# A change to a kernel

A Trainium2 kernel in raw Bass. Each change is traced through the code before it is run; then its result is given, and at the end why.

## The inputs

The reference program's inputs, by name, type and shape:

~~~text
x: float32 [8, 128, 128]
ctx_768: float32 [8, 128, 96]
L0_attn_W_in: float32 [128, 684]
L0_attn_W_out: float32 [256, 128]
L0_attn_dt_bias: float32 [4]
L0_attn_D_param: float32 [4]
L0_attn_Bn_g: float32 [64]
L0_attn_Bn_b: float32 [64]
L0_attn_Cn_g: float32 [64]
L0_attn_Cn_b: float32 [64]
L0_xattn_w_q: float32 [128, 1024]
L0_xattn_w_kv: float32 [96, 2048]
L0_xattn_w_out: float32 [1024, 128]
L0_xattn_b_out: float32 [128]
L0_ffn_w1: float32 [8, 512, 128]
L0_ffn_w2: float32 [8, 128, 256]
L0_ffn_router_w: float32 [8, 128]
L1_attn_W_qkv: float32 [384, 128]
L1_attn_b_qkv: float32 [384]
L1_attn_W_out: float32 [128, 128]
L1_attn_b_out: float32 [128]
L1_xattn_Wq: float32 [128, 1024]
L1_xattn_Wk: float32 [96, 1024]
L1_xattn_Wv: float32 [96, 1024]
L1_xattn_Wo: float32 [1024, 128]
L1_xattn_bo: float32 [128]
L1_xattn_q_down: float32 [128, 32]
L1_xattn_q_up: float32 [32, 1024]
L1_xattn_q_alpha: float32 [1]
L1_xattn_k_down: float32 [96, 32]
L1_xattn_k_up: float32 [32, 1024]
L1_xattn_k_alpha: float32 [1]
L1_xattn_v_down: float32 [96, 32]
L1_xattn_v_up: float32 [32, 1024]
L1_xattn_v_alpha: float32 [1]
L1_xattn_o_down: float32 [1024, 32]
L1_xattn_o_up: float32 [32, 128]
L1_xattn_o_alpha: float32 [1]
L1_xattn_Wk_ipa: float32 [96, 1024]
L1_xattn_Wv_ipa: float32 [96, 1024]
L1_ffn_w_router: float32 [128, 8]
L1_ffn_w_gating: float32 [128, 8]
L1_ffn_w_gate: float32 [8, 128, 512]
L1_ffn_w_up: float32 [8, 128, 512]
L1_ffn_w_down: float32 [8, 512, 128]
~~~

## The kernel

This version passes the check below. Parts that the changes do not touch are left out, as marked.

~~~python
from contextlib import ExitStack
import numpy as np
import concourse.bass as bass
from concourse import mybir
F32 = mybir.dt.float32
BF16 = mybir.dt.bfloat16
F32R = mybir.dt.float32r
ALU = mybir.AluOpType
ACT = mybir.ActivationFunctionType
AX = mybir.AxisListType.X
P = 128
NB = 8
D = 128
DC = 96
EPS = 1e-5
# ... lines 16 to 26 left out
DI = 256
SH = 4
NS = 64
NA = 32
class Order:
    def __init__(self, eng, sem, i=0, per=0):
        self.eng, self.sem, self.i, self.per, self.n = eng, sem, i, per, 0
    def mark(self, ins):
        ins.then_inc(self.sem, 1)
        self.n += 1
        return self.n
    def wait(self, n=None):
        self.eng.wait_ge(self.sem, self.i * self.per + (self.n if n is None else n))
    def after(self, ins):
        self.mark(ins)
        self.wait()
    def close(self):
        assert self.n == self.per, f"the body has {self.n} ordered steps"
def bc(ap, shape):
    return ap.to_broadcast(list(shape))
class Program:
    def __init__(self, nc, ctx, early_ctx, cross0_ctx, a, out):
        self.nc, self.ctx, self.a, self.out = nc, ctx, a, out
        sb, self.sb = self.sbuf, self.sbuf
        self.bank = [ctx.enter_context(nc.psum_tensor(f"bank{n}", [P, 512], F32)) for n in range(8)]
        self.x = sb("x", [P, NB + 1, D])
        self.ctx_t = sb("ctx_t", [DC, NB + 1, P])
        self.ident = sb("ident", [P, P])
        self.ident_bf = sb("ident_bf", [P, P], BF16)
        self.sel = sb("sel", [P, NH, P], BF16)
        self.live_sems = []
        self.neg_half = sb("neg_half", [P, NB])
        self.zero = sb("zero", [P, 1])
# ... lines 60 to 72 left out
        self.ssm = {"w_in": early("ss_w_in", [P, 2 * DI + 2 * NS + 3 * SH + NA]), "gb": early("ss_gb", [P, 2, 2, NS]),
                    "dtb": early("ss_dtb", [P, SH]), "dpar": early("ss_dpar", [P, SH]), "w_out": early("ss_w_out", [P, 2, D])}
# ... lines 75 to 77 left out
    def wait_loads(self, eng, group):
        eng.wait_ge(self.in_sem[group], self.in_count[group])
    def sbuf(self, name, shape, dt=F32, ctx=None, side="left"):
        return (ctx or self.ctx).enter_context(self.nc.sbuf_tensor("sb_" + name, shape, dt, side=side))
    def sems(self, prefix, names):
        got = [self.nc.alloc_semaphore(name=f"{prefix}_{n}") for n in names.split()]
        self.live_sems += got
        return got
# ... lines 86 to 93 left out
def load_first_weights(pg, sp, fold0):
    a, ssm = pg.a, pg.ssm
# ... lines 96 to 101 left out
def load_later_weights(pg, sp):
    a, sw = pg.a, pg.self_w
    pg.load(sp, "w_out", pg.ssm["w_out"][:, :, :], a["L0_attn_W_out"].rearrange("(t p) d -> p t d", p=P))
    for c in range(1, NCH):
        pg.load(sp, "sel", pg.sel[32 * c:32 * c + 32, :, :], pg.sel[0:32, :, :])
# ... lines 107 to 109 left out
    pg.load(sp, "self", sw["bo"][:, :], a["L1_attn_b_out"].partition_broadcast(P))
    bqk = a["L1_attn_b_qkv"][0:2 * D].rearrange("(k t c w) -> c w k t", k=2, t=NH // NCH, c=NCH)
    with pg.nc.allow_non_contiguous_dma("biases of the queries and keys, one per partition"):
        for c in range(NCH):
# ... lines 114 to 146 stand in the diff
                                        fill=1.0, base=-part * NH, pattern=[[-1, NH], [0, P]],
                                        channel_multiplier=1).then_inc(const_done, 1)
        @block.vector
        def _(dve):
            dve.wait_ge(iota_done, 1)
# ... lines 152 to 166 stand in the diff
                act.wait_ge(ctx_tr, 4 * h + 4)
# ... lines 168 to 197 stand in the diff
    def __init__(self, pg, ctx):
        self.pg = pg
        (self.c_high_done, self.c_low_done, self.ones_done, self.wvt_ready, self.wvt_copied, self.g_ready, self.g_high_done,
         self.g_low_done, self.vo_ready, self.vo_read, self.vo_read_dve) = pg.sems("fo", (
            "c_high c_low ones_done wv_transposed wv_t_copied g_ready g_high g_low vo_ready vo_copied vo_copied_late"))
        sb = lambda n, s, dt=F32: pg.sbuf(f"c0_{n}", s, dt, ctx=ctx, side="right")
# ... lines 204 to 207 left out
        self.g_ps, self.vo_ps = pg.bank[6:8], pg.bank[0:6]
    def batches(self, t, h):
        return t[:, 4 * h:4 * h + 4, :].rearrange("c b k -> c (b k)")
    def scalar_context(self, h):
        self.pg.nc.scalar.copy(self.batches(self.c_high, h), self.pg.bank[h][0:DC, :]).then_inc(self.c_high_done, 1)
    def vector_context(self, dve, h):
        dve.wait_ge(self.c_high_done, h + 1)
        self.pg.nc.vector.tensor_tensor(self.batches(self.c_low, h), self.pg.bank[h][0:DC, :], self.batches(self.c_high, h),
                                        ALU.subtract).then_inc(self.c_low_done, 1)
# ... lines 217 to 219 left out
    def tensor_transposes(self, pe):
        self.pg.wait_loads(pe, "fold0")
        for t in range(NT):
            mm = self.pg.nc.tensor.transpose(self.g_ps[t // 4][:, (t % 4) * P:(t % 4) * P + DC], self.wv[:, t * P:(t + 1) * P],
                                             self.pg.ident[0:DC, 0:DC])
            if t % 4 == 3:
                mm.then_inc(self.wvt_ready, 1)
    def scalar_transposes(self, act):
        for k in range(2):
            act.wait_ge(self.wvt_ready, k + 1)
            self.pg.nc.scalar.copy(self.wv_t[:, 4 * k:4 * k + 4, :],
                                   self.g_ps[k][:, :].rearrange("p (t c) -> p t c", t=4)[:, :, 0:DC]).then_inc(self.wvt_copied, 1)
    def tensor_products(self, pe, k):
        pe.wait_ge(self.wvt_copied, 2)
        if k:
            pe.wait_ge(self.g_low_done, 2)
        for t in range(4 * k, 4 * k + 4):
            for g in range(2):
                rows = slice(64 * g, 64 * g + 64)
                mm = self.pg.nc.tensor.matmul(self.g_ps[g][0:DC, (t % 4) * P:(t % 4 + 1) * P], self.wv_t[rows, t, :],
                                              self.wo[rows, t, :], start=True, stop=True)
                if t % 4 == 3:
                    mm.then_inc(self.g_ready, 1)
    def product_bank(self, n):
        return self.g_ps[n % 2][0:DC, :].rearrange("c (h d) -> c h d", d=D)
    def scalar_products(self, act, k):
        for n in (2 * k, 2 * k + 1):
            act.wait_ge(self.g_ready, n + 1)
            self.pg.nc.scalar.copy(self.g_high[:, heads_of(n), :], self.product_bank(n)).then_inc(self.g_high_done, 1)
    def vector_products(self, dve, k):
        for n in (2 * k, 2 * k + 1):
            dve.wait_ge(self.g_high_done, n + 1)
            self.pg.nc.vector.tensor_tensor(self.g_low[:, heads_of(n), :], self.product_bank(n), self.g_high[:, heads_of(n), :],
                                            ALU.subtract).then_inc(self.g_low_done, 1)
    def tensor_values(self, pe, k):
        b, heads = k // 4, slice(4 * (k % 4), 4 * (k % 4) + 4)
        if k >= len(self.vo_ps):
            pe.wait_ge(self.vo_read, k - len(self.vo_ps) + 1)
        for i, (cp, gp) in enumerate(((self.c_low, self.g_high), (self.c_high, self.g_low), (self.c_high, self.g_high))):
            mm = self.pg.nc.tensor.matmul(self.vo_ps[k % len(self.vo_ps)][:, :], cp[:, b, :],
                                          gp[:, heads, :].rearrange("c h d -> c (h d)"), start=(i == 0), stop=(i == 2))
        mm.then_inc(self.vo_ready, 1)
    def scalar_values(self, act, k):
        act.wait_ge(self.vo_ready, k + 1)
        self.pg.nc.scalar.copy(self.pg.vo0[:, k // 4, 4 * (k % 4):4 * (k % 4) + 4, 0:D],
                               self.vo_ps[k % len(self.vo_ps)][:, :].rearrange("p (h d) -> p h d", d=D)).then_inc(self.vo_read, 1)
    def vector_values(self, dve, k):
        dve.wait_ge(self.vo_ready, k + 1)
        self.pg.nc.vector.tensor_copy(self.pg.vo0[:, k // 4, 4 * (k % 4):4 * (k % 4) + 4, 0:D],
                                      self.vo_ps[k % len(self.vo_ps)][:, :].rearrange("p (h d) -> p h d", d=D)).then_inc(self.vo_read_dve, 1)
class FoldLowRank:
    NI = NB * IPA
    def __init__(self, pg, ctx):
        self.pg, self.w = pg, pg.cross_w[1]
        self.alpha_scaled, self.ready, self.read, self.zeroed = pg.sems("fl", "alpha_scaled ready read zeroed")
        sb = lambda n, s: pg.sbuf(f"fl_{n}", s, ctx=ctx)
# ... lines 276 to 290 left out
        pg, w, nc = self.pg, self.w, self.pg.nc
# ... lines 292 to 312 left out
        pg, w, nc, u = self.pg, self.w, self.pg.nc, f"{c}{h}"
# ... lines 314 to 348 left out
    def scalar_image(self, act):
        act.wait_ge(self.ready, self.count["image"])
        act.wait_ge(self.zeroed, 2)
# ... lines 352 to 357 left out
    def scalar_product(self, act, c, h):
# ... lines 359 to 361 left out
        self.pg.nc.scalar.copy(self.half(c, h), self.bank(u)[0:rows, :]).then_inc(self.read, 1)
    def scalar_wq_t(self, act, h):
        u = f"wq_t{h}"
        act.wait_ge(self.ready, self.count[u])
        self.pg.nc.scalar.copy(self.wq_t[:, 4 * h:4 * h + 4, :].rearrange("p t d -> p (t d)"), self.bank(u)[:, :]).then_inc(self.read, 1)
    def gpsimd_zeros(self, pool):
        for t in self.img2:
            self.pg.nc.gpsimd.memset(t[:, :, :, :], 0.0).then_inc(self.zeroed, 1)
# ... lines 370 to 396 left out
def alibi_chunk(pg, c, done):
    for r in range(HPC):
        slope = -float(np.float32(2.0 ** (-8.0 * (NCH * r + c) / NH)))
# ... lines 400 to 419 stand in the diff
        bst = sb("bst", [P, NB, 2, 6])
        bmv = sb("bmv", [P, NB, 2, 2])
        bve = sb("bve", [P, 2 * NB])
        brs = sb("brs", [P, 2 * NB])
        half2 = sb("half2", [P, 2 * NB])
# ... lines 425 to 435 stand in the diff
        turns = sb("turns", [P, 2, NB * NA])
        rem = sb("rem", [P, 2, NB * NA])
        trig = room[:, 3 * 512:4 * 512].rearrange("p (k b n) -> p k b n", k=2, b=NB)
        r0 = sb("r0", [P, NB, NA])
        r1 = sb("r1", [P, NB, NA])
        r2 = sb("r2", [P, NB, NA])
        r3 = sb("r3", [P, NB, NA])
# ... lines 443 to 448 stand in the diff
            pg.wait_loads(sp, "w_in")
            load_later_weights(pg, sp)
        @block.gpsimd
        def _(pool):
            nc.gpsimd.memset(half2[:, :], -0.5).then_inc(masks0, 1)
# ... lines 454 to 461 stand in the diff
                nc.gpsimd.affine_select(out=m[:, :], in_=m[:, :], compare_op=op, fill=fill, base=base,
                                        pattern=[[step, P]], channel_multiplier=mul).then_inc(masks_done, 1)
            fold0.gpsimd_ones()
            pool.wait_ge(bc_var_ready, 1)
# ... lines 466 to 556 stand in the diff
            o.wait()
            for b in range(NB):
                for k in range(2):
                    o.mark(V.bn_aggr(bmv[:, b, k, :], bst[:, b, k, :]))
            o.wait()
            V.tensor_scalar(bve[:, :], bmv[:, :, :, 1].rearrange("p b k -> p (b k)"), EPS, None,
                            ALU.add).then_inc(bc_var_ready, 1)
            dve.wait_ge(sp_ln, 1)
            o.after(V.scalar_tensor_tensor(pu[:, :, :, :].rearrange("p b k h -> p (b k h)"), u[:, :, :, :].rearrange("p b k h -> p (b k h)"),
                                           0.0, lu[:, :, :, :].rearrange("p b k h -> p (b k h)"), ALU.max, ALU.add))
            dt = pu[:, :, 0, :]
            o.mark(V.tensor_scalar(au[:, :, 1, :], pu[:, :, 1, :], -1.0, -1e-4, ALU.mult, ALU.min))
            o.after(V.tensor_reduce(dtm[:, :, 0], dt, AX, ALU.add))
# ... lines 570 to 582 stand in the diff
            o.wait()
            o.after(V.tensor_scalar(turns[:, :, :], turns[:, :, :], MAGIC, None, ALU.add))
            o.after(V.tensor_scalar(turns[:, :, :], turns[:, :, :], -MAGIC, None, ALU.add))
            for k in range(2):
                o.mark(V.scalar_tensor_tensor(rem[:, k, :], turns[:, k, :], -HI, ph, ALU.mult, ALU.add))
            o.wait()
            o.after(V.scalar_tensor_tensor(rem[:, :, :].rearrange("p k n -> p (k n)"), turns[:, :, :].rearrange("p k n -> p (k n)"),
                                           -(TP - HI), rem[:, :, :].rearrange("p k n -> p (k n)"), ALU.mult, ALU.add))
# ... lines 591 to 596 stand in the diff
            o.after(V.tensor_tensor(bn[:, :, :, :], bn[:, :, :, :],
                                    bc(brs[:, :].rearrange("p (b k) -> p b k", b=NB).unsqueeze(3), [P, NB, 2, NS]), ALU.mult))
# ... lines 599 to 604 stand in the diff
                ev = bn[:, :, k, 0:NS:2]
                od = bn[:, :, k, 1:NS:2]
                o.mark(V.tensor_tensor(r0[:, :, :], ev, cos, ALU.mult))
                o.mark(V.tensor_tensor(r1[:, :, :], od, sin, ALU.mult))
                o.mark(V.tensor_tensor(r2[:, :, :], ev, sin, ALU.mult))
                o.after(V.tensor_tensor(r3[:, :, :], od, cos, ALU.mult))
                o.mark(V.tensor_tensor(br[:, :, k, 0:NS:2], r0[:, :, :], r1[:, :, :], ALU.subtract))
# ... lines 612 to 624 stand in the diff
    w_out = pg.ssm["w_out"]
    with ExitStack() as ctx:
        low_rank_weights(pg, ctx)
        fold = FoldLowRank(pg, ctx)
        (bc_in, rl_in, bct_ready, bct_copied, cb_ready, lg_ready, cbm_done, e_done, g_done, xs_done, own_done, y_ready,
         summed, y_done, yt_ready, yt_copied, o_ready, x_done) = pg.sems("sm", (
            "bc_in rl_in bct_ready bct_copied cb_ready decay_sum_ready cb_masked decay_done mix_ready xs_done own_done y_ready "
            "summed y_done yt_ready yt_copied out_ready x_done"))
        two = lambda n, s: [pg.sbuf(f"sm_{n}{p}", s, ctx=ctx) for p in range(2)]
        bcs, bct = two("bcs", [P, 3 * NS]), two("bct", [NS, 2, P])
# ... lines 635 to 641 left out
        def _(sp):
# ... lines 643 to 645 left out
        def _(pool):
            for n in range(NB):
# ... lines 648 to 651 left out
                nc.gpsimd.tensor_copy(bcs[n % 2][:, 0:2 * NS], br[:, n].rearrange("p k n -> p (k n)")).then_inc(bc_in, 1)
                nc.gpsimd.tensor_copy(bcs[n % 2][:, 2 * NS:], br[:, n, 0, :]).then_inc(bc_in, 1)
        @block.tensor
        def _(pe):
            def transpose_bc(n, p):
                pe.wait_ge(bc_in, 2 * n + 2)
                for k in range(2):
                    nc.tensor.transpose(bc_ps[p][:, k * P:(k + 1) * P], bcs[p][:, k * NS:k * NS + P],
                                        pg.ident[:, :]).then_inc(bct_ready, 1)
            def sum_decays(n, p):
                pe.wait_ge(rl_in, SH * (n + 1))
# ... lines 663 to 701 left out
        def _(act):
            def copy_bct(n, p):
                act.wait_ge(bct_ready, 2 * n + 2)
                nc.scalar.copy(bct[p][:, :, :].rearrange("n k l -> n (k l)"), bc_ps[p][0:NS, 0:2 * P]).then_inc(bct_copied, 1)
            def exp(n, p):
                act.wait_ge(lg_ready, n + 1)
                nc.scalar.activation(e[p][:, :, :].rearrange("p h l -> p (h l)"), lg_ps[p][:, :], ACT.Exp).then_inc(e_done, 1)
            def triangle_decays(n, p):
                if n >= 2:
                    act.wait_ge(lg_ready, n - 1)
                for h in range(SH):
                    nc.scalar.mul(rl[p][:, h, :], upper[:, :], logd[:, n, h:h + 1]).then_inc(rl_in, 1)
# ... lines 714 to 720 left out
            def turn(j, p, ahead, nxt):
# ... lines 722 to 725 left out
                nc.scalar.copy(yt[p][:, :, :].rearrange("p t l -> p (t l)"), y_ps[p][:, DI:2 * DI]).then_inc(yt_copied, 1)
# ... lines 727 to 733 left out
        def _(dve):
            V = nc.vector
            def weigh_x(n, p):
                xn = zx[:, n, DI:2 * DI].rearrange("p (h n) -> p h n", h=SH)
                V.tensor_tensor(xs[p][:, :, :], xn, bc(past[:, n].unsqueeze(2), [P, SH, NS]), ALU.mult).then_inc(xs_done, 1)
                V.tensor_tensor(t1[p][:, :, :], xn, bc(now[:, n].unsqueeze(2), [P, SH, NS]), ALU.mult).then_inc(own_done, 1)
            def mask_bc(n, p):
                dve.wait_ge(cb_ready, n + 1)
                V.tensor_tensor(cbm[p][:, :], bc_ps[p][:, 256:384], strict[:, :], ALU.mult).then_inc(cbm_done, 1)
            def mix(n, p):
                dve.wait_ge(e_done, n + 1)
                dve.wait_ge(cbm_done, n + 1)
                V.tensor_tensor(g[p][:, :, :], e[p][:, :, :], bc(cbm[p][:, :].unsqueeze(1), [P, SH, P]), ALU.mult).then_inc(g_done, 1)
# ... lines 747 to 751 left out
            def turn(j, p, ahead, nxt):
# ... lines 753 to 755 left out
                V.tensor_tensor(t, y_ps[p][:, 0:DI], t, ALU.add).then_inc(summed, 1)
                dve.wait_ge(summed, j + 1)
                V.tensor_tensor(y[p][:, :], t, zx[:, j, 0:DI], ALU.mult).then_inc(y_done, 1)
# ... lines 759 to 769 left out
    sb = lambda n, s: pg.sbuf(f"c1_{n}", s)
    w = {n: sb(n, [P if n in "qo" else DC, INNER]) for n in "qkvo"}
    w["o"] = w["o"][:, :].rearrange("p (t d) -> p t d", t=NT)
    w["bias"] = sb("bias", [P, D])
# ... lines 774 to 796 left out
    w, sb = pg.cross_w[1], lambda n, s: pg.sbuf(n, s, ctx=ctx)
# ... lines 798 to 811 left out
def cross_attention(pg, layer, side, ffn):
# ... lines 813 to 815 left out
    with ExitStack() as ctx:
        (split_ready, var_ready, rstd_ready, norm_order, xn_ready, proj_ready, proj_read, wvt_ready, wvt_copied, g_ready,
         g_high_done, g_low_done, c_high_done, c_low_done, ones_done, s_ready, s_read, nm_ready, st_ready, exp_done, av_ready,
         rinv_done, o_done, img_out_added, half_done, sum_order, x_done, last_sum) = pg.sems(f"ca{layer}", (
# ... lines 820 to 822 left out
        if layer:
            (img_ready, img_max, img_order, img_shifted, img_exp, p2_ready) = pg.sems("ca1_image", (
                "scores_ready max_done order shifted exp_done p_ready"))
        sb = lambda n, s, dt=F32: pg.sbuf(f"ca{layer}_{n}", s, dt, ctx=ctx, side=side)
        some = lambda k, n, s, dt=F32: [sb(f"{n}{p}", s, dt) for p in range(k)]
        st, mv, ve, rs = sb("st", [P, NB, 6]), sb("mv", [P, NB, 2]), sb("ve", [P, NB]), sb("rs", [P, NB])
        xn, xt = some(2, "xn", [P, D]), some(2, "xt", [P, P])
# ... lines 830 to 875 left out
        before = {u: max([count[v] for v in uses[:i] if bank_of(v) == bank_of(u)], default=0) for i, u in enumerate(uses)}
        block = ctx.enter_context(nc.Block())
        @block.sync
        def _(sp):
# ... lines 880 to 886 left out
        def _(pool):
# ... lines 888 to 928 left out
                nc.gpsimd.tensor_tensor(total[:, 0, :], total[:, 0, :], w["bias"][:, :], ALU.add).then_inc(sum_order, 1)
# ... lines 930 to 938 left out
                    nc.gpsimd.tensor_tensor(pg.x[:, LAST, :], pg.x[:, LAST, :], w["bias"][:, :], ALU.add).then_inc(last_sum, 1)
# ... lines 940 to 951 left out
        def _(pe):
# ... lines 953 to 1145 left out
        def _(act):
# ... lines 1147 to 1237 left out
        def _(dve):
# ... lines 1239 to 1379 left out
        self.pg, self.w = pg, pg.cross_w[1]
# ... lines 1381 to 1389 left out
    def tensor_values(self, pe):
        pe.wait_ge(self.qk_copied, 1)
        for t in range(NT):
            mm = self.pg.nc.tensor.matmul(self.ps[:, t * 64:(t + 1) * 64], self.w["o"][:, t, :],
                                          self.w["img2"][0][:, t, :, :].rearrange("p g n -> p (g n)"), start=True, stop=True)
        mm.then_inc(self.vw_ready, 1)
    def tensor_transposes(self, pe, half):
        pe.wait_ge(self.vw_copied, 1)
        if half:
            pe.wait_ge(self.vt_copied, 1)
        for b in range(4 * half, 4 * half + 4):
            mm = self.pg.nc.tensor.transpose(self.vt_ps[0:NH * IPA, (b % 4) * P:(b % 4 + 1) * P],
                                             self.vwb[:, b, :, :].rearrange("p h k -> p (h k)"), self.pg.ident[:, :])
        mm.then_inc(self.vt_ready, 1)
# ... lines 1404 to 1407 left out
    def scalar_values(self, act):
        act.wait_ge(self.vw_ready, 1)
        self.pg.nc.scalar.copy(self.vwb[:, :, :, :], self.ps[:, :].rearrange("p (h b k) -> p b h k", h=NH, b=NB)).then_inc(self.vw_copied, 1)
    def scalar_transposes(self, act, half):
        act.wait_ge(self.vt_ready, half + 1)
        self.pg.nc.scalar.copy(self.w["vw"][:, 4 * half:4 * half + 4, :].rearrange("n b d -> n (b d)"),
                               self.vt_ps[0:NH * IPA, :]).then_inc(self.vt_copied, 1)
def self_attention(pg):
# ... lines 1416 to 1420 left out
    with ExitStack() as ctx:
# ... lines 1422 to 1429 left out
        sb = lambda n, s, dt=F32: pg.sbuf(f"sa_{n}", s, dt, ctx=ctx, side="right")
# ... lines 1431 to 1434 left out
        st, mv, ve, rs = sb("st", [P, NB, 6]), sb("mv", [P, NB, 2]), sb("ve", [P, NB]), sb("rs", [P, NB])
        xn, xt = some(2, "xn", [P, D]), some(2, "xt", [P, P])
# ... lines 1437 to 1451 left out
        def _(pool):
# ... lines 1453 to 1471 left out
        def _(pe):
# ... lines 1473 to 1620 left out
        def _(act):
# ... lines 1622 to 1678 left out
        def _(dve):
# ... lines 1680 to 1776 left out
class FeedForward:
    EARLY = NB - 2
    def __init__(self, pg, layer, ctx, side):
        self.pg, self.layer = pg, layer
# ... lines 1781 to 1793 left out
        sb = lambda n, s, dt=F32: pg.sbuf(f"ff{layer}_{n}", s, dt, ctx=ctx, side=side)
        two = lambda n, s, dt=F32: [sb(f"{n}{p}", s, dt) for p in range(2)]
        self.st, self.mv, self.ve, self.rs = sb("st", [P, NB, 6]), sb("mv", [P, NB, 2]), sb("ve", [P, NB]), sb("rs", [P, NB])
        self.xn, self.xt = two("xn", [P, D]), sb("xt", [P, NB, P])
# ... lines 1798 to 1805 left out
    def sync_load(self, sp, e):
        a, p = self.pg.a, e % 2
        w_in = (self.w_in_even, self.w_in_odd)[p]
# ... lines 1809 to 1828 left out
        V = self.pg.nc.vector
# ... lines 1830 to 1886 left out
        sb = lambda n, s, dt=F32: self.pg.sbuf(f"ff{layer}_{n}", s, dt, ctx=ctx, side=side)
        self.high, self.low = self.high + [sb("high1", [P, 2, F], F32R)], self.low + [sb("low1", [P, 2, F], F32R)]
        self.cw = sb("cw", [P, NE, NB])
        self.lg, self.mx, self.sm, self.pr = (sb("lg", [P, NB, K, NE]), sb("mx", [P, NB, K]), sb("sm", [P, NB, K]),
                                              sb("pr", [P, NB, K, NE]))
# ... lines 1892 to 1896 left out
        bank = self.pg.bank
# ... lines 1898 to 1901 left out
    def weights_low(self, eng, compute, n):
# ... lines 1903 to 1907 left out
        else:
            compute.tensor_tensor(self.low[p][:, :, :].rearrange("p g f -> p (g f)"), self.wt_ps[0][:, 0:2 * F],
                                  self.high[p][:, :, :].rearrange("p g f -> p (g f)"), ALU.subtract).then_inc(self.w_low, 1)
# ... lines 1911 to 1936 left out
    def tensor(self, pe, last_sum):
        pg, layer, nc, K, FT, EARLY, BK = self.pg, self.layer, self.pg.nc, self.K, self.FT, self.EARLY, self.BK
        PER, TB, F = 2 * FT, HALF // P, FT * P
        xt, xs, w_router, down, high, low, h = self.xt, self.xs, self.w_router, self.down, self.high, self.low, self.h
# ... lines 1941 to 1943 left out
        down_copied, lg_read, lg_ready, late_copied, xt_copied, low_ready = (
# ... lines 1945 to 1994 left out
        if not layer:
            pe.wait_ge(late_copied, 1)
            nc.tensor.transpose(self.router_ps, self.w_nat[:, :], pg.ident[0:NE, 0:NE]).then_inc(self.router_t_ready, 1)
# ... lines 1998 to 2021 left out
    def scalar(self, act):
        pg, layer, nc, K, FT, EARLY, BK = self.pg, self.layer, self.pg.nc, self.K, self.FT, self.EARLY, self.BK
# ... lines 2024 to 2029 left out
        def weights_high(e):
            p = e % 2
            if layer:
# ... lines 2033 to 2035 left out
                nc.scalar.copy(high[p][:, :, :], self.gate_up[p][:, :, :]).then_inc(w_high, 1)
            else:
# ... lines 2038 to 2040 left out
                nc.scalar.copy(high[p][:, :, :].rearrange("p g f -> p (g f)"), wt_ps[0][:, 0:2 * F]).then_inc(w_high, 1)
                act.wait_ge(wt_ready, 2 * e)
                nc.scalar.copy(down[p][:, :, :].rearrange("p t d -> p (t d)"), wt_ps[1][:, 0:F]).then_inc(down_copied, 1)
# ... lines 2044 to 2058 left out
        if not layer:
            act.wait_ge(self.router_t_ready, 1)
            nc.scalar.copy(self.w_router[:, :], self.router_ps).then_inc(self.router_t_copied, 1)
# ... lines 2062 to 2066 left out
        nc.scalar.activation(lg[:, :, :, :], lg[:, :, :, :], ACT.Exp).then_inc(e_done, 1)
# ... lines 2068 to 2072 left out
    def vector(self, dve):
        pg, layer, nc, K, FT, EARLY, BK = self.pg, self.layer, self.pg.nc, self.K, self.FT, self.EARLY, self.BK
        PER, TB, F = 2 * FT, HALF // P, FT * P
        s, h, cw, lg, mx, sm, pr, rank, gt, eq, lower = (self.s, self.h, self.cw, self.lg, self.mx, self.sm, self.pr, self.rank,
# ... lines 2077 to 2080 left out
        order_sem = self.order_sem
        o, V = Order(dve, order_sem), nc.vector
        cw_be = cw[:, :, :].rearrange("p e b -> p b e")
        def router_shift():
# ... lines 2085 to 2090 left out
            V.tensor_tensor(lg[:, :, :, :], lg[:, :, :, :], bc(mx[:, :, :].unsqueeze(3), [P, NB, K, NE]),
                            ALU.subtract).then_inc(sub_done, 1)
# ... lines 2093 to 2121 left out
        def add(e, n):
# ... lines 2123 to 2125 left out
            for b in range(TB):
                ins = V.scalar_tensor_tensor(pg.x[:, n * TB + b, :], y_ps[n][:, b * D:(b + 1) * D],
# ... lines 2128 to 2145 left out
def store(pg):
    nc = pg.nc
    with ExitStack() as ctx:
        out_done, = pg.sems("st", "out_done")
        block = ctx.enter_context(nc.Block())
        @block.sync
        def _(sp):
            sp.dma_start(pg.out.rearrange("b l d -> l b d"), pg.x[:, 0:NB, :]).then_inc(out_done, 16)
            sp.wait_ge(out_done, 16)
def decoder(nc, a, out):
    with ExitStack() as ctx:
        early_ctx, cross0_ctx = ExitStack(), ExitStack()
# ... lines 2158 to 2165 stand in the diff
        early_ctx.close()
        pg.recycle_sems()
        with ExitStack() as ffn_ctx:
            cross_attention(pg, 0, "right", FeedForward(pg, 0, ffn_ctx, "left"))
# ... lines 2170 to 2201 left out
~~~

## The check

Each version is built for the chip and then run in the instruction-level simulator with its race detector on. The run must end, and the outputs must be finite and agree with the reference within bounds. A version can fail by a data race, a semaphore race, a deadlock, NaN or inf, wrong values, a read of memory that it has not written, or a refusal by the build. The simulator fills memory that was never written with NaN and refuses most reads of bytes that still belong to an earlier tile.

## Change 1, to the kernel above

~~~diff
--- before.py
+++ after.py
@@ -114,33 +114,41 @@
             for k in range(2):
                 pg.load(sp, "self", sw["bqk"][32 * c:32 * c + D // NH, k, :], bqk[c][:, k, :])
     load_cross1_weights(pg, sp)
-def setup(pg, fold0):
+def setup(pg, fold0, norm):
     nc, a = pg.nc, pg.a
     with ExitStack() as ctx:
-        x_in, ctx_in, zeroed, bias_zeroed, const_done, ctx_tr, ctx_cp, iota_done, dist_done = pg.sems(
-            "su", "x_in ctx_in zeroed bias_zeroed const_done ctx_transposed ctx_copied iota_done dist_done")
+        (x_in, x_in_late, ctx_in, zeroed, bias_zeroed, const_done, half_done, ctx_tr, ctx_cp, iota_done, dist_done, order_sem, var_ready,
+         rstd_ready, xn_ready) = pg.sems("su", (
+            "x_in x_in_late ctx_in zeroed bias_zeroed const_done half_done ctx_transposed ctx_copied iota_done dist_done order var_ready "
+            "rstd_ready xn_ready"))
+        st, mv, ve, rs, xn = norm
         ctx_sb = pg.sbuf("ctx_sb", [P, NB, DC], ctx=ctx)
         block = ctx.enter_context(nc.Block())
         @block.sync
         def _(sp):
+            for h in range(2):
+                sp.dma_start(pg.x[:, 4 * h:4 * h + 4, :], a["x"].rearrange("b l d -> l b d")[:, 4 * h:4 * h + 4, :]).then_inc((x_in, x_in_late)[h], 16)
             sp.dma_start(ctx_sb[:, :, :], a["ctx_768"].rearrange("b k c -> k b c")).then_inc(ctx_in, 16)
-            sp.dma_start(pg.x[:, 0:NB, :], a["x"].rearrange("b l d -> l b d")).then_inc(x_in, 16)
             load_first_weights(pg, sp, fold0)
-            sp.wait_ge(x_in, 16)
+            sp.wait_ge(x_in_late, 16)
         @block.gpsimd
         def _(pool):
+            nc.gpsimd.memset(pg.neg_half[:, :], -0.5).then_inc(half_done, 1)
             nc.gpsimd.iota(pg.dist_i[:, :], pattern=[[-1, P]], base=0, channel_multiplier=1).then_inc(iota_done, 1)
-            for t in (pg.ident[:, :], pg.ident_bf[:, :], pg.sel[0:32, :, :]):
+            for t in (pg.ident[:, :], pg.ident_bf[:, :]):
                 nc.gpsimd.memset(t, 0.0).then_inc(zeroed, 1)
             nc.gpsimd.memset(pg.self_w["bqk"][:, :, :], 0.0).then_inc(bias_zeroed, 1)
-            nc.gpsimd.memset(pg.neg_half[:, :], -0.5).then_inc(const_done, 1)
             nc.gpsimd.memset(pg.zero[:, :], 0.0).then_inc(const_done, 1)
             nc.gpsimd.memset(pg.x[:, NB, :], 0.0).then_inc(const_done, 1)
             nc.gpsimd.memset(pg.ctx_t[:, NB, :], 0.0).then_inc(const_done, 1)
-            pool.wait_ge(zeroed, 3)
+            pool.wait_ge(zeroed, 2)
             for t in (pg.ident, pg.ident_bf):
                 nc.gpsimd.affine_select(out=t[:, :], in_=t[:, :], compare_op=ALU.not_equal, fill=1.0,
                                         base=0, pattern=[[-1, P]], channel_multiplier=1).then_inc(const_done, 1)
+            pool.wait_ge(half_done, 1)
+            pool.wait_ge(var_ready, 1)
+            nc.gpsimd.tensor_tensor(rs[:, :], ve[:, :], pg.neg_half[:, :], ALU.pow).then_inc(rstd_ready, 1)
+            nc.gpsimd.memset(pg.sel[0:32, :, :], 0.0).then_inc(const_done, 1)
             for part in range(2):
                 pool.wait_ge(const_done, 6 + part)
                 nc.gpsimd.affine_select(out=pg.sel[0:32, :, :], in_=pg.sel[0:32, :, :], compare_op=ALU.not_equal,
@@ -152,15 +160,30 @@
             nc.vector.tensor_copy(pg.dist[:, :], pg.dist_i[:, :]).then_inc(dist_done, 1)
             dve.wait_ge(dist_done, 1)
             nc.vector.scalar_tensor_tensor(pg.dist[:, :], pg.dist[:, :], -1.0, pg.dist[:, :], ALU.mult, ALU.max).then_inc(dist_done, 1)
-            for h in range(2):
-                fold0.vector_context(dve, h)
+            o = Order(dve, order_sem)
+            for b in range(NB):
+                if b % 4 == 0:
+                    dve.wait_ge((x_in, x_in_late)[b // 4], 16)
+                o.mark(nc.vector.bn_stats(st[:, b, :], pg.x[:, b, :]))
+            for b in range(NB):
+                o.wait(b + 1)
+                o.mark(nc.vector.bn_aggr(mv[:, b, :], st[:, b, :]))
+            o.wait()
+            nc.vector.tensor_scalar(ve[:, :], mv[:, :, 1], EPS, None, ALU.add).then_inc(var_ready, 1)
+            dve.wait_ge(rstd_ready, 1)
+            for b in range(NB):
+                nc.vector.tensor_scalar(xn[:, b, :], pg.x[:, b, :], mv[:, b, 0:1], rs[:, b:b + 1],
+                                        ALU.subtract, ALU.mult).then_inc(xn_ready, 1)
         @block.tensor
         def _(pe):
-            pe.wait_ge(const_done, 6)
+            pe.wait_ge(const_done, 5)
             pe.wait_ge(ctx_in, 16)
             for b in range(NB):
                 nc.tensor.transpose(pg.bank[b // 4][0:DC, (b % 4) * P:(b % 4 + 1) * P], ctx_sb[:, b, :],
                                     pg.ident[:, :]).then_inc(ctx_tr, 1)
+            for b in range(NB):
+                pe.wait_ge(xn_ready, b + 1)
+                nc.tensor.transpose(pg.bank[2 + b // 4][:, (b % 4) * P:(b % 4 + 1) * P], xn[:, b, :], pg.ident[:, :])
         @block.scalar
         def _(act):
             for h in range(2):
@@ -168,30 +191,16 @@
                 nc.scalar.copy(pg.ctx_t[:, 4 * h:4 * h + 4, :].rearrange("c b k -> c (b k)"),
                                pg.bank[h][0:DC, :]).then_inc(ctx_cp, 1)
                 fold0.scalar_context(h)
-def norm_all(pg, dve, order, st, mv, ve, var_ready, rstd_ready, rs, xn, xn_ready):
-    nc = pg.nc
-    for b in range(NB):
-        order.mark(nc.vector.bn_stats(st[:, b, :], pg.x[:, b, :]))
-    for b in range(NB):
-        order.wait(b + 1)
-        order.mark(nc.vector.bn_aggr(mv[:, b, :], st[:, b, :]))
-    order.wait()
-    nc.vector.tensor_scalar(ve[:, :], mv[:, :, 1], EPS, None, ALU.add).then_inc(var_ready, 1)
-    dve.wait_ge(rstd_ready, 1)
-    for b in range(NB):
-        nc.vector.tensor_scalar(xn[:, b, :], pg.x[:, b, :], mv[:, b, 0:1], rs[:, b:b + 1],
-                                ALU.subtract, ALU.mult).then_inc(xn_ready, 1)
 def norm_all_buffers(pg, ctx, name):
-    return (pg.sbuf(f"{name}_st", [P, NB, 6], ctx=ctx), pg.sbuf(f"{name}_mv", [P, NB, 2], ctx=ctx),
-            pg.sbuf(f"{name}_ve", [P, NB], ctx=ctx), pg.sbuf(f"{name}_rs", [P, NB], ctx=ctx),
-            pg.sbuf(f"{name}_xn", [P, NB, D], ctx=ctx))
-def state_space(pg, ctx, fold0):
+    sb = lambda n, s: pg.sbuf(f"{name}_{n}", s, ctx=ctx, side="right")
+    return sb("st", [P, NB, 6]), sb("mv", [P, NB, 2]), sb("ve", [P, NB]), sb("rs", [P, NB]), sb("xn", [P, NB, D])
+def state_space(pg, ctx, fold0, xn):
     sb = lambda n, s: pg.sbuf(f"ss_{n}", s, ctx=ctx)
     zx, br = sb("zx", [P, NB, 2 * DI]), sb("br", [P, NB, 2, NS])
     logd, past, now = (sb(n, [P, NB, SH]) for n in ("logd", "past", "now"))
     upper, strict, after = (sb(n, [P, P]) for n in ("upper", "strict", "after"))
     ssm = zx, br, logd, past, now, upper, strict, after
-    state_space_project(pg, fold0, *ssm)
+    state_space_project(pg, fold0, xn, *ssm)
     return ssm
 class FoldOutputs:
     USES = 4 * NB
@@ -400,20 +409,19 @@
         pg.nc.gpsimd.tensor_scalar(pg.alibi_bf[:, c, r, :], pg.dist[:, :], slope, None, ALU.mult).then_inc(done, 1)
         if c % 2:
             pg.nc.gpsimd.tensor_scalar(pg.alibi[:, c // 2, r, :], pg.dist[:, :], slope, None, ALU.mult).then_inc(done, 1)
-def state_space_project(pg, fold0, zx, br, logd, past, now, upper, strict, after):
+def state_space_project(pg, fold0, xn, zx, br, logd, past, now, upper, strict, after):
     nc, a = pg.nc, pg.a
     NBC = 2 * NS + 3 * SH + NA
     AN = 2 * NS + 3 * SH
     with ExitStack() as ctx:
-        (var_ready, rstd_ready, xn_ready, xt_ready, xt_copied, zx_ready, small_ready, zx_copied,
-         small_copied, bc_var_ready, bc_rstd_ready, masks0, masks_done, order_sem, sp_in, sp_exp, sp_one, sp_ln, sg_done,
-         phase_in, phase_ready, trig_in, trig_done, adt_ready, dec_done, shift_in, shifted, silu_done) = pg.sems("sp", (
-            "var_ready rstd_ready xn_ready xt_ready xt_copied zx_ready small_ready zx_copied "
-            "small_copied bc_var_ready bc_rstd_ready masks_zeroed masks_done order softplus_in softplus_exp softplus_one "
-            "softplus_ln sigmoid_done phase_in phase_ready trig_in trig_done adt_ready decay_done shift_in shifted silu_done"))
+        (xt_copied, zx_ready, small_ready, zx_copied,
+         small_copied, bc_var_ready, bc_rstd_ready, masks0, masks_done, order_sem, sp_in, sp_exp, sp_ln, table_loaded,
+         phase_in, phase_ready, trig_in, trig_done, adt_ready, shift_in, shifted, silu_done) = pg.sems("sp", (
+            "xt_copied zx_ready small_ready zx_copied "
+            "small_copied bc_var_ready bc_rstd_ready masks_zeroed masks_done order softplus_in softplus_exp "
+            "softplus_ln table_loaded phase_in phase_ready trig_in trig_done adt_ready shift_in shifted silu_done"))
         sb = lambda n, s: pg.sbuf("sp_" + n, s, ctx=ctx)
         w_in, gb, dtb, dpar = (pg.ssm[n] for n in ("w_in", "gb", "dtb", "dpar"))
-        st, mv, ve, rs, xn = norm_all_buffers(pg, ctx, "sp")
         xt = sb("xt", [P, NB, P])
         room = pg.shared[:, :, :].rearrange("p c k -> p (c k)")
         sm = room[:, 0:NB * NBC].rearrange("p (b n) -> p b n", b=NB)
@@ -425,11 +433,10 @@
         bn = xn[:, :, :].rearrange("p b (k n) -> p b k n", k=2)
         shift = sb("shift", [P, P])
         u = sb("u", [P, NB, 2, SH])
-        au = sb("au", [P, NB, 2, SH])
-        eu = sb("eu", [P, NB, 2, SH])
+        au = sb("au", [P, NB, 3, SH])
+        eu = sb("eu", [P, NB, 3, SH])
         lu = sb("lu", [P, NB, 2, SH])
         pu = sb("pu", [P, NB, 2, SH])
-        tr = sb("tr", [P, NB, SH])
         te = sb("te", [P, NB, SH])
         dtm = sb("dtm", [P, NB, 1])
         ang = sb("ang", [P, NB, NA])
@@ -443,6 +450,8 @@
         sh_in = sb("sh_in", [P, 2, NB * SH])
         cb = sb("cb", [P, NB, NS])
         cbd = sb("cbd", [P, NB, 1])
+        small_ps = pg.bank[4], pg.bank[5], pg.bank[0], pg.bank[1]
+        LATE = 8
         block = ctx.enter_context(nc.Block())
         @block.sync
         def _(sp):
@@ -454,8 +463,6 @@
             for m in (upper, strict, after):
                 nc.gpsimd.memset(m[:, :], 1.0).then_inc(masks0, 1)
             nc.gpsimd.memset(shift[:, :], 0.0).then_inc(masks0, 1)
-            pool.wait_ge(var_ready, 1)
-            nc.gpsimd.tensor_tensor(rs[:, :], ve[:, :], pg.neg_half[:, :], ALU.pow).then_inc(rstd_ready, 1)
             pool.wait_ge(masks0, 5)
             for m, base, mul, step, op, fill in ((upper, 0, -1, 1, ALU.is_ge, 0.0), (strict, 0, -1, 1, ALU.is_gt, 0.0),
                                                  (after, -1, 1, -1, ALU.is_gt, 0.0), (shift, -1, 1, -1, ALU.not_equal, 1.0)):
@@ -466,91 +473,98 @@
             nc.gpsimd.tensor_tensor(brs[:, :], bve[:, :], half2[:, :], ALU.pow).then_inc(bc_rstd_ready, 1)
         @block.tensor
         def _(pe):
-            for b in range(NB):
-                pe.wait_ge(xn_ready, b + 1)
-                nc.tensor.transpose(pg.bank[b // 4][:, (b % 4) * P:(b % 4 + 1) * P], xn[:, b, :],
-                                    pg.ident[:, :]).then_inc(xt_ready, 1)
-            fold0.tensor_transposes(pe)
-            pg.wait_loads(pe, "w_in")
-            for b in range(NB):
+            def project_small(b):
                 pe.wait_ge(xt_copied, b // 4 + 1)
+                if b == 4:
+                    pe.wait_ge(fold0.c_low_done, 2)
+                mm = nc.tensor.matmul(small_ps[b // 2][:, (b % 2) * NBC:(b % 2 + 1) * NBC], xt[:, b, :], w_in[:, 2 * DI:],
+                                      start=True, stop=True)
+                if b % 2:
+                    mm.then_inc(small_ready, 1)
+            def project_zx(b):
+                pe.wait_ge(xt_copied, 2)
                 if b >= 2:
                     pe.wait_ge(zx_copied, b - 1)
                 nc.tensor.matmul(pg.bank[2 + b % 2][:, :], xt[:, b, :], w_in[:, 0:2 * DI],
                                  start=True, stop=True).then_inc(zx_ready, 1)
-                if b >= 2:
-                    pe.wait_ge(small_copied, b - 1)
-                nc.tensor.matmul(pg.bank[4 + b % 2][:, 0:NBC], xt[:, b, :], w_in[:, 2 * DI:],
-                                 start=True, stop=True).then_inc(small_ready, 1)
-                if b in (2, 5):
-                    fold0.tensor_products(pe, b // 3)
-            pe.wait_ge(fold0.c_low_done, 2)
+            fold0.tensor_transposes(pe)
+            pg.wait_loads(pe, "w_in")
+            for b in range(NB):
+                project_small(b)
+            project_zx(0)
+            project_zx(1)
+            fold0.tensor_products(pe, 0)
+            project_zx(2)
+            pe.wait_ge(masks_done, 4)
+            pe.wait_ge(phase_in, 1)
+            pe.wait_ge(small_copied, 4)
+            nc.tensor.matmul(pg.bank[4][:, 0:NB * NA], upper[:, :], ang[:, :, :].rearrange("p b n -> p (b n)"),
+                             start=True, stop=True).then_inc(phase_ready, 1)
+            project_zx(3)
+            project_zx(4)
+            fold0.tensor_products(pe, 1)
+            for b in range(5, NB):
+                project_zx(b)
+            pe.wait_ge(shift_in, 2)
             pe.wait_ge(fold0.g_low_done, 4)
-            for k in range(6):
+            nc.tensor.matmul(pg.bank[7][:, 0:2 * NB * SH], shift[:, :], sh_in[:, :, :].rearrange("p k n -> p (k n)"),
+                             start=True, stop=True).then_inc(shifted, 1)
+            for k in range(fold0.USES):
                 if k == 2:
                     pe.wait_ge(zx_copied, NB)
                 if k == 4:
-                    pe.wait_ge(small_copied, NB)
-                fold0.tensor_values(pe, k)
-            pe.wait_ge(masks_done, 4)
-            pe.wait_ge(phase_in, 1)
-            nc.tensor.matmul(pg.bank[6][:, 0:NB * NA], upper[:, :], ang[:, :, :].rearrange("p b n -> p (b n)"),
-                             start=True, stop=True).then_inc(phase_ready, 1)
-            pe.wait_ge(shift_in, 2)
-            nc.tensor.matmul(pg.bank[7][:, 0:2 * NB * SH], shift[:, :], sh_in[:, :, :].rearrange("p k n -> p (k n)"),
-                             start=True, stop=True).then_inc(shifted, 1)
-            for k in range(6, fold0.USES):
+                    pe.wait_ge(trig_in, 1)
                 fold0.tensor_values(pe, k)
         @block.scalar
         def _(act):
-            for h in range(2):
-                act.wait_ge(xt_ready, 4 * h + 4)
-                nc.scalar.copy(xt[:, 4 * h:4 * h + 4, :].rearrange("p b l -> p (b l)"),
-                               pg.bank[h][:, :]).then_inc(xt_copied, 1)
-            fold0.scalar_transposes(act)
-            for b in range(NB):
+            def copy_zx(b):
                 act.wait_ge(zx_ready, b + 1)
                 nc.scalar.copy(zx[:, b, :], pg.bank[2 + b % 2][:, :]).then_inc(zx_copied, 1)
-                if b in (3, 6):
-                    fold0.scalar_products(act, b // 3 - 1)
-            act.wait_ge(sp_in, 1)
+            for h in range(2):
+                nc.scalar.copy(xt[:, 4 * h:4 * h + 4, :].rearrange("p b l -> p (b l)"), pg.bank[2 + h][:, :]).then_inc(xt_copied, 1)
+            fold0.scalar_transposes(act)
+            nc.scalar.activation(eu[:, 0, 0, 0:1], pg.zero[:, :], ACT.Exp).then_inc(table_loaded, 1)
+            act.wait_ge(table_loaded, 1)
+            act.wait_ge(sp_in, 2)
             nc.scalar.activation(eu[:, :, :, :], au[:, :, :, :], ACT.Exp, scale=-1.0).then_inc(sp_exp, 1)
             act.wait_ge(sp_exp, 1)
-            nc.scalar.activation(lu[:, :, :, :], eu[:, :, :, :], ACT.Ln, bias=1.0).then_inc(sp_ln, 1)
-            for k in range(3):
-                fold0.scalar_values(act, k)
+            nc.scalar.activation(lu[:, :, :, :], eu[:, :, 0:2, :], ACT.Ln, bias=1.0).then_inc(sp_ln, 1)
+            copy_zx(0)
+            copy_zx(1)
+            fold0.scalar_products(act, 0)
+            for b in range(2, 5):
+                copy_zx(b)
             act.wait_ge(adt_ready, 1)
             nc.scalar.activation(sh_in[:, 0, :], logd[:, :, :].rearrange("p b h -> p (b h)"), ACT.Exp).then_inc(shift_in, 1)
-            act.wait_ge(sg_done, 1)
-            nc.scalar.activation(te[:, :, :], tr[:, :, :], ACT.Sigmoid).then_inc(dec_done, 1)
-            for k in range(3, 9):
+            fold0.scalar_products(act, 1)
+            for b in range(5, NB):
+                copy_zx(b)
+            for k in range(4):
                 fold0.scalar_values(act, k)
             act.wait_ge(trig_in, 1)
             nc.scalar.activation(trig[:, :, :, :].rearrange("p k b n -> p (k b n)"),
                                  rem[:, :, :].rearrange("p k n -> p (k n)"), ACT.Sin).then_inc(trig_done, 1)
             act.wait_ge(zx_copied, NB)
             nc.scalar.activation(zx[:, :, 0:DI], zx[:, :, 0:DI], ACT.Silu).then_inc(silu_done, 1)
-            for k in range(9, fold0.USES - 6):
+            for k in range(4, fold0.USES - LATE):
                 fold0.scalar_values(act, k)
         @block.vector
         def _(dve):
             o = Order(dve, order_sem)
             V = nc.vector
-            norm_all(pg, dve, o, st, mv, ve, var_ready, rstd_ready, rs, xn, xn_ready)
-            for b in range(NB):
-                dve.wait_ge(small_ready, b + 1)
-                V.tensor_copy(sm[:, b, :], pg.bank[4 + b % 2][:, 0:NBC]).then_inc(small_copied, 1)
-                if b in (3, 6):
-                    fold0.vector_products(dve, b // 3 - 1)
-            dve.wait_ge(small_copied, NB)
+            for h in range(2):
+                fold0.vector_context(dve, h)
+            for k in range(4):
+                dve.wait_ge(small_ready, k + 1)
+                V.tensor_copy(sm[:, 2 * k:2 * k + 2, :], small_ps[k][:, 0:2 * NBC].rearrange("p (b n) -> p b n", b=2)).then_inc(small_copied, 1)
+            dve.wait_ge(small_copied, 4)
             pg.wait_loads(dve, "ssm_par")
+            V.tensor_copy(au[:, :, 2, :], sm[:, :, 2 * NS + 2 * SH:AN]).then_inc(sp_in, 1)
             V.tensor_tensor(u[:, :, 0, :], sm[:, :, 2 * NS:2 * NS + SH],
                             bc(dtb[:, :].unsqueeze(1), [P, NB, SH]), ALU.add).then_inc(order_sem, 1)
             o.n += 1
             o.after(V.tensor_copy(u[:, :, 1, :], sm[:, :, 2 * NS + SH:2 * NS + 2 * SH]))
-            V.scalar_tensor_tensor(au[:, :, :, :].rearrange("p b k h -> p (b k h)"), u[:, :, :, :].rearrange("p b k h -> p (b k h)"),
-                                   -1.0, u[:, :, :, :].rearrange("p b k h -> p (b k h)"), ALU.mult, ALU.max).then_inc(sp_in, 1)
-            V.tensor_copy(tr[:, :, :], sm[:, :, 2 * NS + 2 * SH:AN]).then_inc(sg_done, 1)
+            V.scalar_tensor_tensor(au[:, :, 0:2, :], u[:, :, :, :], -1.0, u[:, :, :, :], ALU.mult, ALU.max).then_inc(sp_in, 1)
             for b in range(NB):
                 for k in range(2):
                     o.mark(V.bn_stats(bst[:, b, k, :], sm[:, b, k * NS:(k + 1) * NS]))
@@ -570,13 +584,15 @@
             V.tensor_tensor(logd[:, :, :], au[:, :, 1, :], dt, ALU.mult).then_inc(adt_ready, 1)
             o.after(V.tensor_scalar(dtm[:, :, :], dtm[:, :, :], 1.0 / SH, None, ALU.mult))
             V.tensor_tensor(ang[:, :, :], sm[:, :, AN:], bc(dtm[:, :, :], [P, NB, NA]), ALU.mult).then_inc(phase_in, 1)
-            dve.wait_ge(dec_done, 1)
+            o.after(V.tensor_scalar(te[:, :, :], eu[:, :, 2, :], 1.0, None, ALU.add))
+            o.after(V.reciprocal(te[:, :, :], te[:, :, :]))
             o.after(V.tensor_tensor(now[:, :, :], te[:, :, :], dt, ALU.mult))
             V.tensor_tensor(sh_in[:, 1, :].rearrange("p (b h) -> p b h", b=NB), dt, now[:, :, :],
                             ALU.subtract).then_inc(shift_in, 1)
+            fold0.vector_products(dve, 0)
             MAGIC, TP = 1.5 * 2.0 ** 23, 2 * np.pi
             HI = 6.28125
-            ph = pg.bank[6][:, 0:NB * NA]
+            ph = pg.bank[4][:, 0:NB * NA]
             dve.wait_ge(phase_ready, 1)
             for k in range(2):
                 o.mark(V.tensor_scalar(turns[:, k, :], ph, 1 / TP, 0.25 * k, ALU.mult, ALU.add))
@@ -591,6 +607,7 @@
             o.after(V.tensor_scalar(rem[:, 1, :], rem[:, 1, :], TP / 4, None, ALU.add))
             PI = float(np.nextafter(np.float32(np.pi), np.float32(0)))
             V.tensor_scalar(rem[:, :, :], rem[:, :, :], PI, -PI, ALU.min, ALU.max).then_inc(trig_in, 1)
+            fold0.vector_products(dve, 1)
             dve.wait_ge(bc_rstd_ready, 1)
             o.after(V.tensor_tensor(bn[:, :, :, :], sm[:, :, 0:2 * NS].rearrange("p b (k n) -> p b k n", k=2),
                                     bc(bmv[:, :, :, 0:1], [P, NB, 2, NS]), ALU.subtract))
@@ -599,6 +616,10 @@
             for k, op in ((0, ALU.mult), (1, ALU.add)):
                 o.after(V.tensor_tensor(bn[:, :, :, :], bn[:, :, :, :],
                                         bc(gb[:, k:k + 1, :, :], [P, NB, 2, NS]), op))
+            dve.wait_ge(shifted, 1)
+            nd = pg.bank[7][:, 0:2 * NB * SH].rearrange("p (k b h) -> p k b h", k=2, b=NB)
+            o.after(V.tensor_tensor(past[:, :, :], nd[:, 0], now[:, :, :], ALU.mult))
+            o.mark(V.tensor_tensor(past[:, :, :], nd[:, 1], past[:, :, :], ALU.add))
             dve.wait_ge(trig_done, 1)
             sin, cos = trig[:, 0, :, :], trig[:, 1, :, :]
             for k in range(2):
@@ -612,13 +633,9 @@
                 o.after(V.tensor_tensor(br[:, :, k, 1:NS:2], r2[:, :, :], r3[:, :, :], ALU.add))
             o.after(V.tensor_tensor(cb[:, :, :], br[:, :, 0, :], br[:, :, 1, :], ALU.mult))
             o.after(V.tensor_reduce(cbd[:, :, 0], cb[:, :, :], AX, ALU.add))
-            dve.wait_ge(shifted, 1)
-            nd = pg.bank[7][:, 0:2 * NB * SH].rearrange("p (k b h) -> p k b h", k=2, b=NB)
-            o.after(V.tensor_tensor(past[:, :, :], nd[:, 0], now[:, :, :], ALU.mult))
-            o.mark(V.tensor_tensor(past[:, :, :], nd[:, 1], past[:, :, :], ALU.add))
             o.after(V.tensor_tensor(now[:, :, :], now[:, :, :], bc(cbd[:, :, :], [P, NB, SH]), ALU.mult))
             o.after(V.tensor_tensor(now[:, :, :], now[:, :, :], bc(dpar[:, :].unsqueeze(1), [P, NB, SH]), ALU.add))
-            for k in range(fold0.USES - 6, fold0.USES):
+            for k in range(fold0.USES - LATE, fold0.USES):
                 fold0.vector_values(dve, k)
 def state_space_mix(pg, zx, br, logd, past, now, upper, strict, after):
     nc = pg.nc
@@ -2158,8 +2175,9 @@
         pg = Program(nc, ctx, early_ctx, cross0_ctx, a, out)
         with ExitStack() as fold_ctx:
             fold0 = FoldOutputs(pg, fold_ctx)
-            setup(pg, fold0)
-            ssm = state_space(pg, early_ctx, fold0)
+            norm = norm_all_buffers(pg, fold_ctx, "sp")
+            setup(pg, fold0, norm)
+            ssm = state_space(pg, early_ctx, fold0, norm[-1])
         w0 = pg.cross_w[0]
         w0["q"], w0["k"] = (pg.sbuf(f"c0_{n}", [P if n == "q" else DC, INNER], ctx=cross0_ctx, side="right") for n in "qk")
         state_space_mix(pg, *ssm)
~~~

### Trace

1. Hunks in order.
 - `setup`: x arrives in two DMAs (`x_in`, `x_in_late`). Pool gets `half_done`, and the `sel` memset moves after the `pow`. DVE does the layer norm (st, mv, ve, xn), with rs from Pool's `pow`. PE adds eight transposes of `xn` into banks 2 and 3. `vector_context` leaves.
 - `norm_all` goes. The norm buffers move to the right side under `fold_ctx`.
 - `state_space_project` semaphores: xt_ready, sg_done, dec_done and others go; table_loaded comes.
 - `au`, `eu` grow to three parts and `tr` goes. `small_ps` = banks 4, 5, 0, 1, and `LATE = 8`.
 - Pool: the `pow` is gone from the second block.
 - PE: new order; the phase product goes to bank 4, the shift product to bank 7, and values k=0..31 run in one loop.
 - ACT: Exp/Ln come first, zx copies are interleaved, and values run 0..3 and then 4..`USES - LATE`.
 - DVE: context halves, paired small copies, sigmoid by reciprocal, `past` earlier, and values for the last `LATE`.
 - `decoder`: passes `norm` and `norm[-1]`.

2. Name counts. The setup tuple has 15 targets and 15 words. The sp tuple has 22 targets; its strings give 4 + 8 + 10 = 22. Setup gains 6 semaphores and sp loses 6, so the total is unchanged.

3. Setup `const_done`. The memsets of zero, x and ctx_t give 3, and the two affine selects give 5. PE's `pe.wait_ge(const_done, 5)` is met when ident is done. The `sel` memset gives 6 and the parts wait 6 and 7. Can the sel memset stand in for an ident select? Each Q7 core is strict FIFO and an instruction completes when all cores are done, so the sixth increment follows the fifth. `zeroed` now has 2 increments and a wait of 2.

4. Norm in setup. b=0 waits `x_in` 16 and b=4 waits `x_in_late` 16, so each half has its own semaphore. bn_stats marks run 1..8; aggr b=0 waits 1 and b=7 waits 8; `o.wait()` waits 16. `ve` is signalled by `var_ready`. Pool has waited for `half_done` and `var_ready` before the `pow`, and DVE waits `rstd_ready`. Transpose b waits `xn_ready, b + 1`. Each buffer has a writer before its reader. Pool's memset of `pg.x[:, NB, :]` touches no block that DVE reads.

5. Block boundary: ACT copies banks 2 and 3 into `xt` with no wait, and the transposes carry no increment. What orders them? Other results cross this boundary likewise: `dist` leaves setup with no wait on its last write, and `ctx_cp` is never waited on. The block's end code is not printed, so this rests on the block joining the compute engines.

6. Space: the norm buffers stay live alongside project as before, only on the other side. `au` and `eu` add 128 bytes each and `tr` removes 128, a net of 128 bytes. The growth is small and the total cannot be formed.

7. Bank reuse for the small products. b=0,1 take bank 4, columns 0:172 and 172:344, inside 512. b=4 takes bank 0, where context data lies; `pe.wait_ge(fold0.c_low_done, 2)` stands before it, and DVE's `vector_context` itself waits for `c_high_done`. DVE issues those two before any wait on `small_ready`, so no cycle forms. b=7 gives `small_ready` 4. zx 0 in bank 2 waits `xt_copied` 2, which covers ACT's reads of banks 2 and 3.

8. Softplus and sigmoid. DVE gives `sp_in` twice (the copy to `au[:, :, 2, :]` and the max) and ACT waits 2. The dummy Exp writes `eu[:, 0, 0, 0:1]` and ACT waits `table_loaded` before overwriting it. `te` reads `eu[:, :, 2, :]` after `dve.wait_ge(sp_ln, 1)`; ACT issued Ln only after `sp_exp`, so `eu` is written. 1/(1+exp(-x)) is the sigmoid.

9. Cross-engine cycle through the middle. PE: small 0..7, zx 0, 1, products 0, zx 2 (needs `zx_copied` 1), then `phase_in`, which DVE gives needing only `sp_ln`. ACT gives `sp_ln` before any zx copy. DVE then runs `vector_products(dve, 0)`, fed by ACT's products 0, giving `g_low_done` 2. PE: phase, zx 3, zx 4 (needs 3 copies, which ACT has issued), products 1. ACT: adt, products 1, copies 5..7. DVE: `trig_in`, then `g_low_done` 4. PE: shift into bank 7 after that. No wait here lacks its source.

10. Values, first trips. k=0,1 use banks 0,1, read before `small_copied` 4. k=2 waits `zx_copied, NB`. k=4 uses bank 4 and waits `trig_in`, after the last reads of `ph`. k=6 waits `vo_read, k - len(self.vo_ps) + 1` = 1, from ACT's k=0. k=9 waits 4, the last of ACT's first group; k=10 waits 5, from the second group, after Sin and Silu, whose waits `trig_in` and `zx_copied` 8 are met.

11. Values, last trips. `USES` = 4 * 8 = 32 and `vo_ps` has 6 banks. The waits are k=29: 24; k=30: 25; k=31: 26. Who increments `vo_read`? Only `scalar_values`, with `.then_inc(self.vo_read, 1)`. ACT calls it for `range(4)` and `range(4, fold0.USES - LATE)` = 4..23, 24 in all. `vector_values` ends in `.then_inc(self.vo_read_dve, 1)`, another semaphore. So `vo_read` stops at 24.

12. Does the old code settle that count? There ACT ran to `USES - 6` = 26 and k=31 waited exactly 26. The 6 matched the number of banks; 8 does not. At k=30 PE wants 25 and bank 0, last filled by k=24, which DVE now empties under `vo_read_dve`. PE waits for ever. DVE handles k=24..29, then waits for `vo_ready` 31, which PE never gives. `tensor_values` lies outside the diff, so its wait is not adjusted.

13. The rest. `past` reads bank 7 after `shifted`, and PE does not write that bank again. `now` is overwritten only after later `o.after` waits. Neither is a fault.

14. Weighing: no earlier certain fault appears. The unwaited read of banks 2 and 3 rests on the block join. The stall at k=30 holds on every schedule: 24 increments against a wait of 25. The forecast is a hang in the projection block.

Verdict before the run: it deadlocks (chance of passing: 2 in 100).

### Result

The version deadlocked.

~~~text
DeadlockException: Deadlock detected!
simulate(): machine quiescent with 19 timeline(s) still parked — deadlock:
  Core 0: PE is stuck at I-432 (Matmult, kernel.py:268): fo_vo_copied (Sem118) is 24 and must be >= 25. Everything found on this core that adds to it has run; ACT I-530 (TensorCopy, kernel.py:273) is the last in program order.
  Core 0: PL is stuck at I-696 (EventSemaphore, just before kernel.py:669): barrier_Pool_Activation_PE_DVE_SP_gather (Sem96) is 2 and must be >= 4. ACT I-1235 (Dra
~~~

## Trying a fix

Steps 11 and 12 found it: PE's I-432 waits for `fo_vo_copied` (`vo_read`) 25 and holds 24, the wait of k=30. The repair must make k=30 and k=31 wait on `vo_read_dve`; this keeps `LATE = 8`. Pool's barrier wait, 2 of 4, follows; its line is cut.

~~~diff
--- before.py
+++ after.py
@@ -204,4 +204,5 @@
     return ssm
 class FoldOutputs:
+    LATE = 8
     USES = 4 * NB
     def __init__(self, pg, ctx):
@@ -264,5 +265,9 @@
         b, heads = k // 4, slice(4 * (k % 4), 4 * (k % 4) + 4)
         if k >= len(self.vo_ps):
-            pe.wait_ge(self.vo_read, k - len(self.vo_ps) + 1)
+            n, early = k - len(self.vo_ps) + 1, self.USES - self.LATE
+            if n <= early:
+                pe.wait_ge(self.vo_read, n)
+            else:
+                pe.wait_ge(self.vo_read_dve, n - early)
         for i, (cp, gp) in enumerate(((self.c_low, self.g_high), (self.c_high, self.g_low), (self.c_high, self.g_high))):
             mm = self.pg.nc.tensor.matmul(self.vo_ps[k % len(self.vo_ps)][:, :], cp[:, b, :],
@@ -452,5 +457,5 @@
         cbd = sb("cbd", [P, NB, 1])
         small_ps = pg.bank[4], pg.bank[5], pg.bank[0], pg.bank[1]
-        LATE = 8
+        LATE = fold0.LATE
         block = ctx.enter_context(nc.Block())
         @block.sync
~~~

With `early` = 24, k=29 still waits `vo_read` 24, k=30 waits `vo_read_dve` 1 and k=31 waits 2. DVE gives these after k=24 and k=25, whose products PE issued earlier, so no cycle forms and banks 0 and 1 are empty when refilled. No memory or semaphore is added. The remaining risk is a later fault that the stall hid, mainly in blocks not printed. Chance of passing: 90 in 100.

The patched version passed the check.

The run confirms that the stall was the only fault the check meets here; the patched version was not run on a chip. The patch cures it: k=30 and k=31 wait for the engine that reads banks 0 and 1, through DVE's increments for k=24 and k=25. It adds no more order than that reuse needs and gives up no part of the change, since DVE keeps its eight values.

## Why change 1 failed

A wait whose target exceeds all the increments of its semaphore never ends; this follows from the code and the run. Before the change ACT's share, `USES - 6`, equalled the largest target, so the wait in `tensor_values` never needed DVE's semaphore. The Trainium skill's page Debugging Trainium Hangs names unsatisfiable semaphore waits as a cause of hangs, so a chip would hang too (not run).

The trace in hindsight. The forecast was right. Step 11 decided it by counting the increments of `vo_read`, and step 12 named the place, k=30, and tied the old 6 to the number of banks. Step 5 rested on the unprinted end of the block. The patched version keeps those unguarded reads of banks 2 and 3 and passes, which settles the doubt for the simulator only. Steps 6 and 9 also find support: the build gave a program, and PE got past the middle of the block to the values loop.

To carry over. When a change moves part of a loop's consumers to another engine with its own semaphore, recount the producer's reuse wait for the last trips against the increments of the one semaphore it names. A split that equals the number of banks can hide that the wait ignores the second reader.
